# A change to a kernel

A Trainium2 kernel in raw Bass. Each change is traced through the code before it is run; then its result is given, and at the end why.

## The kernel

This version passes the check below.

~~~python
from contextlib import ExitStack
import concourse.bass as bass
from concourse import mybir
F32 = mybir.dt.float32
F32R = mybir.dt.float32r
ALU = mybir.AluOpType
ACT = mybir.ActivationFunctionType
AX_X = mybir.AxisListType.X
HALF = 64
QUAD = 32
QUADS = 4
GROUPS = 3
AHEAD = 11
EARLY = 6
LOW = -1e30
def xattn_ffn_kernel(nc, x, ctx_in, Wq, bq, Wk, bk, sign, scale, out):
    B, T, D = x.shape
    S = ctx_in.shape[1]
    STEPS = B // 2
    C = D // 128
    J = D // QUAD
    KT_N = 12
    Q = S // KT_N
    KPG = KT_N // GROUPS
    GK = KPG * Q
    R = HALF + T
    SCALE = float(D) ** -0.5
    EPS = 1e-5
    MAIN = Q // 16 * 16
    REST = Q - (QUADS - 1) * QUAD
    GAPS = QUAD - REST
    assert Q * KT_N == S and 96 < Q < 128 and T <= HALF and STEPS % 2 == 0 and 6 <= AHEAD <= J
    x_v = x.rearrange("(n b) t d -> n b t d", b=2)
    out_v = out.rearrange("(n b) t d -> n b t d", b=2)
    ctx_rows = ctx_in.rearrange("b s d -> (b s) d")
    with ExitStack() as stack:
        def sb(name, shape):
            return stack.enter_context(nc.sbuf_tensor(name, shape, F32))
        def sb_r(name, shape):
            return stack.enter_context(nc.sbuf_tensor(name, shape, F32R))
        def pb(name, shape):
            return stack.enter_context(nc.psum_tensor(name, shape, F32))
        def sem(name):
            return stack.enter_context(nc.semaphore(name))
        keys = [sb(f"keys{i}", [128, 2, KT_N, D]) for i in range(2)]
        turned = sb("turned", [128, J, 2, KT_N, QUAD])
        wk = keys[1][:, 0, 0:C, :]
        wq = keys[1][:, 1, 0:C, :]
        wqk = sb("wqk", [128, C, D])
        qbias = sb("qbias", [128, C])
        crep = sb("crep", [128, D])
        cconst = sb("cconst", [128, 1])
        smalls = sb("smalls", [128, 2 * C + 1])
        bqc = smalls[:, 0:C]
        bkc = smalls[:, C:2 * C]
        gain = smalls[:, 2 * C:2 * C + 1]
        bprod = sb("bprod", [128, C])
        bsum = sb("bsum", [128, 1])
        signs_high = sb_r("signs_high", [128, C, D])
        signs_low = sb_r("signs_low", [128, C, D])
        gabs = sb("gabs", [128, 1])
        gexp = sb("gexp", [128, 1])
        glog = sb("glog", [128, 1])
        softplus = sb("softplus", [128, 1])
        unused = sb("unused", [128, 1])
        ones = sb("ones", [128, 128])
        ident = sb("ident", [128, 128])
        minus_half = sb("minus_half", [128, 1])
        eps = sb("eps", [128, 1])
        x_norm = sb("x_norm", [128, D])
        x_res = sb("x_res", [128, D])
        xn = sb("xn", [128, D])
        xnT = sb("xnT", [128, C, 2, T])
        crow = [sb(f"crow{i}", [128, 1]) for i in range(2)]
        qT = sb("qT", [128, QUADS, C, 2, T])
        gmax = sb("gmax", [128, QUADS])
        smax = sb("smax", [128, 1])
        cmax = sb("cmax", [128, 1])
        ebias = sb("ebias", [128, 1])
        gsum = sb("gsum", [128, GROUPS])
        rsum = sb("rsum", [128, 1])
        rinv = sb("rinv", [128, 1])
        probs = sb("probs", [128, KT_N, 128])
        cprod = probs[:, 0:D // 128, :].rearrange("p k c -> p (k c)")
        probsT = sb("probsT", [128, KT_N, R])
        acc_k = probs[:, C:2 * C, :].rearrange("p k c -> p (k c)")
        acc_q = probs[:, 2 * C:3 * C, :].rearrange("p k c -> p (k c)")
        x1 = sb("x1", [128, D])
        x1n = sb("x1n", [128, D])
        signs = [x1, x1n] + [probsT[:, 6 * i:6 * i + 6, :].rearrange("p k r -> p (k r)")[:, 0:D] for i in range(2)]
        result = x1n
        x1nT_high = sb_r("x1nT_high", [128, C, R])
        x1nT_low = sb_r("x1nT_low", [128, C, R])
        xstat = sb("xstat", [128, 6])
        xmv = sb("xmv", [128, 2])
        xvar = sb("xvar", [128, 1])
        xrstd = sb("xrstd", [128, 1])
        ystat = sb("ystat", [128, 6])
        ymv = sb("ymv", [128, 2])
        yvar = sb("yvar", [128, 1])
        yrstd = sb("yrstd", [128, 1])
        ygain = [sb(f"ygain{i}", [128, 1]) for i in range(2)]
        scores = pb("scores", [128, QUADS, 512])
        bank_a = pb("bank_a", [128, 512])
        bank_b = pb("bank_b", [128, 512])
        bank_c = pb("bank_c", [128, 512])
        attended = pb("attended", [128, 512])
        w_loaded = [sem(f"w_loaded{i}") for i in range(2)]
        b_loaded = sem("b_loaded")
        sign_loaded = sem("sign_loaded")
        first_loaded = [sem(f"first_loaded{g}") for g in range(GROUPS)]
        keys_loaded = [sem(f"keys_loaded{i}") for i in range(2)]
        x_norm_loaded = sem("x_norm_loaded")
        x_res_loaded = sem("x_res_loaded")
        out_stored = sem("out_stored")
        consts_ready = sem("consts_ready")
        ident_zero = sem("ident_zero")
        x_zeroed = sem("x_zeroed")
        bprod_ready = sem("bprod_ready")
        bsum_ready = sem("bsum_ready")
        acc_k_ready = sem("acc_k_ready")
        acc_q_ready = sem("acc_q_ready")
        setup_mm = sem("setup_mm")
        wqk_copied = sem("wqk_copied")
        qbias_full = sem("qbias_full")
        qbias_ready = sem("qbias_ready")
        crep_full = sem("crep_full")
        crep_ready = sem("crep_ready")
        psum_set = sem("psum_set")
        gabs_ready = sem("gabs_ready")
        gexp_ready = sem("gexp_ready")
        glog_ready = sem("glog_ready")
        softplus_ready = sem("softplus_ready")
        signs_high_ready = sem("signs_high_ready")
        signs_split = sem("signs_split")
        turned_parts = sem("turned_parts")
        turned_ready = sem("turned_ready")
        turned_used = sem("turned_used")
        xstat_ready = sem("xstat_ready")
        xmv_ready = sem("xmv_ready")
        xvar_ready = sem("xvar_ready")
        xrstd_ready = sem("xrstd_ready")
        xn_ready = sem("xn_ready")
        crow_ready = sem("crow_ready")
        xT_full = sem("xT_full")
        xT_copied = sem("xT_copied")
        q_full = sem("q_full")
        q_copied = sem("q_copied")
        first_q_full = sem("first_q_full")
        first_q_copied = sem("first_q_copied")
        first_q_spread_act = sem("first_q_spread_act")
        first_q_spread_dve = sem("first_q_spread_dve")
        q_spread_act = sem("q_spread_act")
        gmax_ready = sem("gmax_ready")
        smax_ready = sem("smax_ready")
        cmax_ready = sem("cmax_ready")
        ebias_ready = sem("ebias_ready")
        exp_ready = sem("exp_ready")
        rsum_ready = sem("rsum_ready")
        rinv_ready = sem("rinv_ready")
        probsT_full = sem("probsT_full")
        probsT_copied = sem("probsT_copied")
        attended_group = sem("attended_group")
        x1_ready = sem("x1_ready")
        ystat_ready = sem("ystat_ready")
        ymv_ready = sem("ymv_ready")
        yvar_ready = sem("yvar_ready")
        yrstd_ready = sem("yrstd_ready")
        ygain_ready = sem("ygain_ready")
        x1n_ready = sem("x1n_ready")
        yT_full = sem("yT_full")
        y_high_ready = sem("y_high_ready")
        y_low_ready = sem("y_low_ready")
        ffn_full = sem("ffn_full")
        result_ready = sem("result_ready")
        last_y_full = sem("last_y_full")
        last_high_ready = sem("last_high_ready")
        last_ffn_full = sem("last_ffn_full")
        last_ready = sem("last_ready")
        block = stack.enter_context(nc.Block())
        def over_steps(engine, step):
            step(0, 0, 0)
            step(1, 1, 0)
            with engine.Fori(0, STEPS // 2 - 3) as i:
                step(i * 2 + 2, 0, i + 1)
                step(i * 2 + 3, 1, i + 1)
            for p in range(STEPS - 4, STEPS):
                step(p, p % 2, p // 2)
        def is_first(p):
            return isinstance(p, int) and p == 0
        def is_second(p):
            return isinstance(p, int) and p == 1
        def is_last(p, back=0):
            return isinstance(p, int) and p >= STEPS - 1 - back
        @block.sync
        def _(sp):
            def load_keys(p, par, g, loaded=None):
                for b in range(2):
                    dst = keys[par][:, b, KPG * g:KPG * (g + 1), :].rearrange("q k d -> q (k d)")
                    at = p * (2 * S) + (b * S + g * GK)
                    if is_last(p) and b == 1 and g == GROUPS - 1:
                        src = ctx_rows[at:at + GK, :].rearrange("(q k) d -> q (k d)", k=KPG)
                        sp.dma_start(dst[0:MAIN], src[0:MAIN]).then_inc(keys_loaded[par], 16)
                        sp.dma_start(dst[MAIN:Q], src[MAIN:Q]).then_inc(keys_loaded[par], 16)
                    else:
                        src = ctx_rows[bass.ds(at, 128 * KPG), :].rearrange("(q k) d -> q (k d)", k=KPG)
                        sp.dma_start(dst, src).then_inc(loaded or keys_loaded[par], 16)
            def load_x(p, dst, loaded):
                src = x_v[bass.ds(p, 1)].rearrange("n b t d -> (n b) t d")
                for b in range(2):
                    sp.dma_start(dst[b * HALF:b * HALF + T, :], src[b]).then_inc(loaded, 16)
            def store(p):
                dst = out_v[bass.ds(p, 1)].rearrange("n b t d -> (n b) t d")
                for b in range(2):
                    sp.dma_start(dst[b], result[b * HALF:b * HALF + T, :]).then_inc(out_stored, 16)
            for i in range(2):
                part = slice(i * C // 2, (i + 1) * C // 2)
                sp.dma_start(wk[:, part, :], Wk.rearrange("(p c) x -> p c x", c=C)[:, part, :]).then_inc(w_loaded[i], 16)
                sp.dma_start(wq[:, part, :], Wq.rearrange("(p c) x -> p c x", c=C)[:, part, :]).then_inc(w_loaded[i], 16)
            sp.wait_ge(x_zeroed, 2)
            load_x(0, x_norm, x_norm_loaded)
            for g in range(GROUPS):
                load_keys(0, 0, g, loaded=first_loaded[g])
            load_x(0, x_res, x_res_loaded)
            for c in range(C):
                sp.dma_start(signs[c][:, :], sign[c * 128:(c + 1) * 128, :]).then_inc(sign_loaded, 16)
            sp.wait_ge(xn_ready, 1)
            load_x(1, x_norm, x_norm_loaded)
            sp.wait_ge(setup_mm, C)
            sp.wait_ge(acc_k_ready, C)
            sp.wait_ge(acc_q_ready, C)
            for g in range(GROUPS):
                load_keys(1, 1, g)
            def step(p, par, half):
                if not is_first(p):
                    sp.wait_ge(x1_ready, p)
                    load_x(p, x_res, x_res_loaded)
                if is_first(p):
                    sp.wait_ge(xn_ready, 2)
                    load_x(2, x_norm, x_norm_loaded)
                else:
                    sp.wait_ge(result_ready, p)
                    store(p - 1)
                if not (is_first(p) or is_last(p, 2)):
                    sp.wait_ge(xn_ready, p + 3)
                    load_x(p + 3, x_norm, x_norm_loaded)
                if not is_last(p, 1):
                    for g in range(GROUPS):
                        sp.wait_ge(attended_group, p * GROUPS + g + 1)
                        load_keys(p + 2, par, g)
                        if is_first(p) and g == 0:
                            sp.wait_ge(xn_ready, 3)
                            load_x(3, x_norm, x_norm_loaded)
            over_steps(sp, step)
            for h in range(2):
                cols = slice(h * D // 2, (h + 1) * D // 2)
                sp.wait_ge(last_ready, h + 1)
                for b in range(2):
                    sp.dma_start(out_v[STEPS - 1, b][:, cols],
                                 result[b * HALF:b * HALF + T, cols]).then_inc(out_stored, 16)
            sp.wait_ge(out_stored, 32 * STEPS + 32)
        @block.gpsimd
        def _(pool):
            nc.gpsimd.memset(ones[:], 1.0).then_inc(consts_ready, 1)
            nc.gpsimd.memset(x_norm[:], 0.0).then_inc(x_zeroed, 1)
            nc.gpsimd.memset(x_res[:], 0.0).then_inc(x_zeroed, 1)
            nc.gpsimd.memset(ident[:], 0.0).then_inc(ident_zero, 1)
            nc.gpsimd.memset(minus_half[:], -0.5).then_inc(consts_ready, 1)
            nc.gpsimd.memset(eps[:], EPS).then_inc(consts_ready, 1)
            pool.wait_ge(ident_zero, 1)
            nc.gpsimd.affine_select(out=ident[:], in_=ident[:], compare_op=ALU.not_equal, fill=1.0, base=0,
                                    pattern=[[-1, 128]], channel_multiplier=1).then_inc(consts_ready, 1)
            pool.wait_ge(consts_ready, 3)
            def x_rstd(p):
                pool.wait_ge(xmv_ready, p + 1)
                nc.gpsimd.tensor_tensor(xvar[0:R, :], xmv[0:R, 1:2], eps[0:R, :], ALU.add).then_inc(xvar_ready, 1)
                pool.wait_ge(xvar_ready, p + 1)
                nc.gpsimd.tensor_tensor(xrstd[0:R, :], xvar[0:R, :], minus_half[0:R, :],
                                        ALU.pow).then_inc(xrstd_ready, 1)
            def y_gain(p, par):
                pool.wait_ge(ymv_ready, p + 1)
                nc.gpsimd.tensor_tensor(yvar[0:R, :], ymv[0:R, 1:2], eps[0:R, :], ALU.add).then_inc(yvar_ready, 1)
                pool.wait_ge(yvar_ready, p + 1)
                nc.gpsimd.tensor_tensor(yrstd[0:R, :], yvar[0:R, :], minus_half[0:R, :],
                                        ALU.pow).then_inc(yrstd_ready, 1)
                if is_first(p):
                    pool.wait_ge(softplus_ready, 1)
                pool.wait_ge(yrstd_ready, p + 1)
                nc.gpsimd.tensor_tensor(ygain[par][0:R, :], yrstd[0:R, :], softplus[0:R, :],
                                        ALU.mult).then_inc(ygain_ready, 1)
            x_rstd(0)
            x_rstd(1)
            def step(p, par, half):
                if not is_first(p):
                    y_gain(p - 1, 1 - par)
                if not is_last(p, 1):
                    x_rstd(p + 2)
            over_steps(pool, step)
            y_gain(STEPS - 1, 1)
        @block.scalar
        def _(act):
            def copy(out_ap, in_ap):
                return nc.scalar.activation(out_ap, in_ap, ACT.Copy)
            def x_copy(p, bank):
                act.wait_ge(xT_full, p + 1)
                copy(xnT[:, :, :, :], bank[:, :].rearrange("p (c b h) -> p c b h", c=C, b=2)[
                    :, :, :, 0:T]).then_inc(xT_copied, 1)
            def first_q_spread(yc):
                act.wait_ge(first_q_copied, yc + 1)
                for s in (1, 3):
                    for i in range(QUADS):
                        f = (i + s) % QUADS
                        copy(qT[QUAD * i:QUAD * (i + 1), s, yc, :, :],
                             qT[QUAD * f:QUAD * (f + 1), 0, yc, :, :]).then_inc(first_q_spread_act, 1)
            def q_spread_two(p):
                act.wait_ge(q_copied, p)
                for i in (0, 2):
                    f = (i + 2) % QUADS
                    copy(qT[QUAD * i:QUAD * (i + 2), 2, :, :, :],
                         qT[QUAD * f:QUAD * (f + 2), 0, :, :, :]).then_inc(q_spread_act, 1)
            def q_spread_odd(p):
                for s in (1, 3):
                    for i in range(QUADS):
                        f = (i + s) % QUADS
                        copy(qT[QUAD * i:QUAD * (i + 1), s, :, :, :],
                             qT[QUAD * f:QUAD * (f + 1), 0, :, :, :]).then_inc(q_spread_act, 1)
            def exps(p):
                act.wait_ge(ebias_ready, p + 1)
                for g in range(GROUPS):
                    nc.scalar.activation(
                        probs[0:R, KPG * g:KPG * (g + 1), :].rearrange("r k (i c) -> r i k c", c=QUAD),
                        scores[0:R, :, KPG * QUAD * g:KPG * QUAD * (g + 1)].rearrange("r i (k c) -> r i k c", c=QUAD),
                        ACT.Exp, bias=ebias[0:R, :], scale=1.0, accum_out=gsum[0:R, g:g + 1]).then_inc(exp_ready, 1)
            def probs_copy(p, g):
                bank = (bank_b[:, :], scores[:, 0, :], scores[:, 1, :])[g]
                act.wait_ge(probsT_full, p * GROUPS + g + 1)
                if is_first(p):
                    act.wait_ge(signs_split, C)
                copy(probsT[0:Q, KPG * g:KPG * (g + 1), :],
                     bank[0:Q, 0:KPG * R].rearrange("q (k r) -> q k r", r=R)).then_inc(probsT_copied, 1)
            def y_high(p):
                act.wait_ge(yT_full, p + 1)
                copy(x1nT_high[:, :, :],
                     bank_b[:, 0:C * R].rearrange("p (c r) -> p c r", c=C)).then_inc(y_high_ready, 1)
            act.dma_start(bqc, bq.rearrange("(p c) -> p c", c=C)).then_inc(b_loaded, 16)
            act.dma_start(bkc, bk.rearrange("(p c) -> p c", c=C)).then_inc(b_loaded, 16)
            act.dma_start(gain, scale.rearrange("(a b) -> a b", a=1).to_broadcast([128, 1])).then_inc(b_loaded, 16)
            act.wait_ge(gabs_ready, 1)
            nc.scalar.activation(gexp[:], gabs[:], ACT.Exp, scale=-1.0).then_inc(gexp_ready, 1)
            act.wait_ge(gexp_ready, 1)
            nc.scalar.activation(glog[:], gexp[:], ACT.Ln, bias=1.0).then_inc(glog_ready, 1)
            nc.scalar.activation(unused[:], gabs[:], ACT.Exp, scale=-1.0)
            x_copy(0, bank_a)
            for xc in range(C):
                act.wait_ge(setup_mm, xc + 1)
                nc.scalar.activation(wqk[:, xc, :], scores[:, xc, :], ACT.Copy, scale=SCALE).then_inc(wqk_copied, 1)
            for yc in range(C):
                first_q_spread(yc)
            act.wait_ge(crep_full, 1)
            nc.scalar.activation(crep[:], attended[:, :], ACT.Copy, scale=SCALE).then_inc(crep_ready, 1)
            act.wait_ge(sign_loaded, 64)
            for c in range(C):
                copy(signs_high[:, c, :], signs[c][:, :]).then_inc(signs_high_ready, 1)
            def step(p, par, half):
                if is_first(p) or is_second(p):
                    x_copy(p + 1, bank_a)
                if not is_first(p):
                    y_high(p - 1)
                exps(p)
                if not (is_first(p) or is_last(p)):
                    q_spread_two(p + 1)
                for g in range(GROUPS):
                    probs_copy(p, g)
                if is_first(p):
                    q_spread_two(p + 1)
                elif not is_last(p, 1):
                    x_copy(p + 2, bank_c)
                if not is_last(p):
                    q_spread_odd(p + 1)
            over_steps(act, step)
            for c in range(C):
                act.wait_ge(last_y_full, c + 1)
                copy(x1nT_high[:, c, :], scores[:, c, 0:R]).then_inc(last_high_ready, 1)
        @block.vector
        def _(dve):
            def turn(p, par, half, j):
                if not is_first(p):
                    dve.wait_ge(turned_used, (p - 1) * J + (j + 1))
                nc.vector.transpose(
                    turned[:, j, :, :, :].rearrange("p b k c -> p (b k) c"),
                    keys[par][:, :, :, QUAD * j:QUAD * (j + 1)].rearrange("p b k c -> p (b k) c")
                ).then_inc(turned_ready, 1)
            def turns(p, par, half, js):
                if js[0] == 0:
                    dve.wait_ge(keys_loaded[par], half * 96 + par * 96 + (16 if is_last(p) else 0))
                for j in js:
                    turn(p, par, half, j)
            def turn_thirds(g, n, j, done):
                ks = slice(KPG * g, KPG * (g + n))
                for b in range(2):
                    mm = nc.vector.transpose(turned[:, j, b, ks, :], keys[0][:, b, ks, QUAD * j:QUAD * (j + 1)])
                mm.then_inc(done, 1)
            def x_stats(p):
                dve.wait_ge(x_norm_loaded, p * 32 + 32)
                nc.vector.bn_stats(xstat[0:R, :], x_norm[0:R, :]).then_inc(xstat_ready, 1)
            def x_aggregate(p):
                nc.vector.bn_aggr(xmv[0:R, :], xstat[0:R, :]).then_inc(xmv_ready, 1)
            def x_normalise(p):
                dve.wait_ge(xrstd_ready, p + 1)
                if not is_first(p):
                    dve.wait_ge(xT_full, p)
                nc.vector.tensor_scalar(xn[0:R, :], x_norm[0:R, :], xmv[0:R, 0:1], xrstd[0:R, :],
                                        ALU.subtract, ALU.mult).then_inc(xn_ready, 1)
            FIRST_Q = (bank_c, attended, bank_a, bank_b)
            def first_q_add(yc):
                dve.wait_ge(first_q_full, yc + 1)
                if yc == 0:
                    dve.wait_ge(qbias_ready, 2)
                nc.vector.tensor_scalar(qT[:, 0, yc, :, :].rearrange("p b t -> p (b t)"), FIRST_Q[yc][:, 0:2 * T],
                                        qbias[:, yc:yc + 1], None, ALU.add).then_inc(first_q_copied, 1)
                dve.wait_ge(first_q_copied, yc + 1)
                for i in (0, 2):
                    f = (i + 2) % QUADS
                    nc.vector.tensor_copy(qT[QUAD * i:QUAD * (i + 2), 2, yc, :, :],
                                          qT[QUAD * f:QUAD * (f + 2), 0, yc, :, :]).then_inc(first_q_spread_dve, 1)
            def c_column(p, par, early=False):
                dve.wait_ge(xn_ready, p + 1)
                if not early:
                    dve.wait_ge(probsT_full, (p - 1) * GROUPS)
                nc.vector.tensor_tensor_reduce(out=cprod[0:R, :], in0=xn[0:R, :], in1=crep[0:R, :], scale=1.0,
                                               scalar=cconst[0:R, :], op0=ALU.mult, op1=ALU.add,
                                               accum_out=crow[par][0:R, :]).then_inc(crow_ready, 1)
            def q_add(p):
                dve.wait_ge(q_full, p)
                nc.vector.tensor_tensor(qT[:, 0, :, :, :].rearrange("p c b t -> p c (b t)"),
                                        bank_c[:, 0:C * 2 * T].rearrange("p (c n) -> p c n", c=C),
                                        qbias[:, :].rearrange("p (c o) -> p c o", o=1).to_broadcast([128, C, 2 * T]),
                                        ALU.add).then_inc(q_copied, 1)
            def softmax_bias(p, par):
                dve.wait_ge(turned_used, p * J + J)
                nc.vector.reduce_max(gmax[0:R, :], scores[0:R, :, 0:KT_N * QUAD], AX_X).then_inc(gmax_ready, 1)
                dve.wait_ge(gmax_ready, p + 1)
                nc.vector.reduce_max(smax[0:R, :], gmax[0:R, :], AX_X).then_inc(smax_ready, 1)
                dve.wait_ge(smax_ready, p + 1)
                dve.wait_ge(crow_ready, p + 1)
                nc.vector.tensor_tensor(cmax[0:R, :], smax[0:R, :], crow[par][0:R, :], ALU.add).then_inc(cmax_ready, 1)
                dve.wait_ge(cmax_ready, p + 1)
                nc.vector.tensor_tensor(ebias[0:R, :], crow[par][0:R, :], cmax[0:R, :],
                                        ALU.subtract).then_inc(ebias_ready, 1)
            def row_sums(p):
                dve.wait_ge(exp_ready, (p + 1) * GROUPS)
                nc.vector.reduce_sum(rsum[0:R, :], gsum[0:R, :], AX_X).then_inc(rsum_ready, 1)
                dve.wait_ge(rsum_ready, p + 1)
                nc.vector.reciprocal(rinv[0:R, :], rsum[0:R, :]).then_inc(rinv_ready, 1)
            def residual(p):
                dve.wait_ge(attended_group, p * GROUPS + GROUPS)
                dve.wait_ge(rinv_ready, p + 1)
                dve.wait_ge(x_res_loaded, p * 32 + 32)
                nc.vector.scalar_tensor_tensor(out=x1[0:R, :], in0=attended[0:R, :], scalar=rinv[0:R, :],
                                               in1=x_res[0:R, :], op0=ALU.mult, op1=ALU.add).then_inc(x1_ready, 1)
            def x1_stats(p):
                dve.wait_ge(x1_ready, p + 1)
                nc.vector.bn_stats(ystat[0:R, :], x1[0:R, :]).then_inc(ystat_ready, 1)
            def x1_aggregate(p):
                nc.vector.bn_aggr(ymv[0:R, :], ystat[0:R, :]).then_inc(ymv_ready, 1)
            def x1_centre(p):
                dve.wait_ge(ymv_ready, p + 1)
                if not is_first(p):
                    dve.wait_ge(yT_full, p)
                    dve.wait_ge(out_stored, p * 32)
                nc.vector.tensor_scalar(x1n[0:R, :], x1[0:R, :], ymv[0:R, 0:1], None,
                                        ALU.subtract).then_inc(x1n_ready, 1)
            def y_low(p):
                dve.wait_ge(y_high_ready, p + 1)
                nc.vector.tensor_tensor(x1nT_low[:, :, :], bank_b[:, 0:C * R].rearrange("p (c r) -> p c r", c=C),
                                        x1nT_high[:, :, :].bitcast(F32), ALU.subtract).then_inc(y_low_ready, 1)
            def finish(p, par):
                dve.wait_ge(ffn_full, p + 1)
                dve.wait_ge(yT_full, p + 1)
                dve.wait_ge(ygain_ready, p + 1)
                nc.vector.scalar_tensor_tensor(out=result[0:R, :], in0=bank_a[0:R, :], scalar=ygain[par][0:R, :],
                                               in1=x1[0:R, :], op0=ALU.mult, op1=ALU.add).then_inc(result_ready, 1)
            dve.wait_ge(b_loaded, 48)
            nc.vector.scalar_tensor_tensor(out=gabs[:], in0=gain, scalar=-1.0, in1=gain,
                                           op0=ALU.mult, op1=ALU.max).then_inc(gabs_ready, 1)
            nc.vector.tensor_tensor(bprod[:], bqc, bkc, ALU.mult).then_inc(bprod_ready, 1)
            def accumulate(acc, w, b, c, ready):
                if c == 0:
                    nc.vector.tensor_scalar(acc, w[:, c, :], b[:, c:c + 1], None, ALU.mult).then_inc(ready, 1)
                else:
                    dve.wait_ge(ready, c)
                    nc.vector.scalar_tensor_tensor(out=acc, in0=w[:, c, :], scalar=b[:, c:c + 1], in1=acc,
                                                   op0=ALU.mult, op1=ALU.add).then_inc(ready, 1)
            for i in range(2):
                dve.wait_ge(w_loaded[i], 32)
                for c in range(i * C // 2, (i + 1) * C // 2):
                    accumulate(acc_k, wk, bqc, c, acc_k_ready)
                    accumulate(acc_q, wq, bkc, c, acc_q_ready)
                if i == 0:
                    dve.wait_ge(bprod_ready, 1)
                    nc.vector.reduce_sum(bsum[:], bprod[:], AX_X).then_inc(bsum_ready, 1)
                    x_stats(0)
                    dve.wait_ge(xstat_ready, 1)
                    x_aggregate(0)
            x_normalise(0)
            dve.wait_ge(glog_ready, 1)
            nc.vector.scalar_tensor_tensor(out=softplus[:], in0=gain, scalar=0.0, in1=glog[:],
                                           op0=ALU.max, op1=ALU.add).then_inc(softplus_ready, 1)
            dve.wait_ge(first_loaded[0], 32)
            for j in range(J):
                turn_thirds(0, 1, j, turned_parts)
            dve.wait_ge(qbias_full, 1)
            nc.vector.tensor_scalar(qbias[:], bank_b[:, 16:16 + C], SCALE, None, ALU.mult).then_inc(qbias_ready, 1)
            nc.vector.tensor_scalar(cconst[:], bank_b[:, 16 + C:17 + C], SCALE, None, ALU.mult).then_inc(qbias_ready, 1)
            dve.wait_ge(wqk_copied, C)
            nc.vector.memset(
                scores[:, QUADS - 1, 0:KT_N * QUAD].rearrange("p (k c) -> p k c", c=QUAD)[:, :, REST:QUAD],
                LOW).then_inc(psum_set, 1)
            dve.wait_ge(first_loaded[1], 32)
            for j in range(EARLY):
                turn_thirds(1, 1, j, turned_parts)
                if j % 2 == 1:
                    first_q_add(j // 2)
            dve.wait_ge(first_loaded[2], 32)
            for j in range(EARLY):
                turn_thirds(2, 1, j, turned_ready)
                if j == 1:
                    for yc in range(EARLY // 2, C):
                        first_q_add(yc)
            for j in range(EARLY, J):
                turn_thirds(1, 2, j, turned_ready)
                if j == J - 4:
                    x_stats(1)
                    dve.wait_ge(xstat_ready, 2)
                if j == J - 3:
                    x_aggregate(1)
            dve.wait_ge(crep_ready, 1)
            c_column(0, 0, True)
            dve.wait_ge(crow_ready, 1)
            x_normalise(1)
            c_column(1, 1, True)
            def step(p, par, half):
                first, last = is_first(p), is_last(p)
                if not first:
                    residual(p - 1)
                    turns(p, par, half, (AHEAD,))
                    x1_stats(p - 1)
                    dve.wait_ge(ystat_ready, p)
                    turns(p, par, half, (AHEAD + 1,))
                    x1_aggregate(p - 1)
                    turns(p, par, half, (AHEAD + 2, AHEAD + 3))
                    x1_centre(p - 1)
                    if not is_last(p, 1):
                        x_stats(p + 2)
                        dve.wait_ge(xstat_ready, p + 3)
                    turns(p, par, half, range(AHEAD + 4, J))
                    if not is_last(p, 1):
                        x_aggregate(p + 2)
                softmax_bias(p, par)
                if not (first or is_last(p, 1)):
                    x_normalise(p + 2)
                if first:
                    dve.wait_ge(signs_high_ready, C)
                    for c in range(C):
                        nc.vector.tensor_tensor(signs_low[:, c, :], signs[c][:, :], signs_high[:, c, :].bitcast(F32),
                                                ALU.subtract).then_inc(signs_split, 1)
                else:
                    y_low(p - 1)
                if not last:
                    q_add(p + 1)
                if not first:
                    finish(p - 1, 1 - par)
                row_sums(p)
                nxt = (p + 1, 1 - par, half + par)
                if not last:
                    turns(*nxt, (0, 1, 2, 3))
                if first:
                    x_stats(2)
                    dve.wait_ge(xstat_ready, 3)
                if not last:
                    turns(*nxt, (4,))
                if first:
                    x_aggregate(2)
                if not last:
                    turns(*nxt, (5, 6))
                if first:
                    x_normalise(2)
                if not last:
                    turns(*nxt, (7,))
                if not is_last(p, 1):
                    c_column(p + 2, par)
                if not last:
                    turns(*nxt, range(8, AHEAD))
            over_steps(dve, step)
            p = STEPS - 1
            residual(p)
            x1_stats(p)
            dve.wait_ge(ystat_ready, p + 1)
            x1_aggregate(p)
            x1_centre(p)
            for c in range(C):
                dve.wait_ge(last_high_ready, c + 1)
                nc.vector.tensor_tensor(x1nT_low[:, c, :], scores[:, c, 0:R], x1nT_high[:, c, :].bitcast(F32),
                                        ALU.subtract).then_inc(y_low_ready, 1)
            dve.wait_ge(ygain_ready, STEPS)
            dve.wait_ge(last_y_full, C)
            for h in range(2):
                cols = slice(h * D // 2, (h + 1) * D // 2)
                dve.wait_ge(last_ffn_full, h + 1)
                nc.vector.scalar_tensor_tensor(out=result[0:R, cols], in0=(bank_a, bank_c)[h][0:R, 0:D // 2],
                                               scalar=ygain[1][0:R, :], in1=x1[0:R, cols],
                                               op0=ALU.mult, op1=ALU.add).then_inc(last_ready, 1)
        @block.tensor
        def _(pe):
            def transpose_x(p, bank):
                pe.wait_ge(xn_ready, p + 1)
                for c in range(C):
                    mm = pe.transpose(bank[:, c * 128:c * 128 + R], xn[0:R, c * 128:(c + 1) * 128], ident[0:R, 0:R])
                mm.then_inc(xT_full, 1)
            def transpose_y(p):
                pe.wait_ge(x1n_ready, p + 1)
                for c in range(C):
                    mm = pe.transpose(bank_b[:, c * R:(c + 1) * R], x1n[0:R, c * 128:(c + 1) * 128], ident[0:R, 0:R])
                mm.then_inc(yT_full, 1)
            def queries(p):
                pe.wait_ge(xT_copied, p + 1)
                for yc in range(C):
                    for xc in range(C):
                        mm = pe.matmul(bank_c[:, yc * 2 * T:(yc + 1) * 2 * T], wqk[:, xc, yc * 128:(yc + 1) * 128],
                                       xnT[:, xc, :, :], start=(xc == 0), stop=(xc == C - 1))
                mm.then_inc(q_full, 1)
            def first_queries():
                pe.wait_ge(xT_copied, 1)
                for yc, bank in enumerate((bank_c, attended, bank_a, bank_b)):
                    if yc == C - 1:
                        pe.wait_ge(qbias_ready, 2)
                    for xc in range(C):
                        mm = pe.matmul(bank[:, 0:2 * T], wqk[:, xc, yc * 128:(yc + 1) * 128], xnT[:, xc, :, :],
                                       start=(xc == 0), stop=(xc == C - 1))
                    mm.then_inc(first_q_full, 1)
            def transpose_probs(p):
                for g in range(GROUPS):
                    bank = (bank_b[:, :], scores[:, 0, :], scores[:, 1, :])[g]
                    pe.wait_ge(exp_ready, p * GROUPS + (1 if g == 0 else GROUPS))
                    for k in range(KPG):
                        mm = pe.transpose(bank[0:Q, k * R:(k + 1) * R], probs[0:R, KPG * g + k, 0:Q], ident[0:R, 0:R])
                    mm.then_inc(probsT_full, 1)
            def attend(p, par):
                if is_first(p):
                    pe.wait_ge(crep_ready, 1)
                else:
                    pe.wait_ge(x1_ready, p)
                for g in range(GROUPS):
                    pe.wait_ge(probsT_copied, p * GROUPS + g + 1)
                    if g == GROUPS - 1 and not is_first(p):
                        pe.wait_ge(result_ready, p)
                    for k in range(KPG * g, KPG * (g + 1)):
                        for b in range(2):
                            mm = pe.matmul(attended[b * HALF:b * HALF + T, :], probsT[0:Q, k, b * HALF:b * HALF + T],
                                           keys[par][0:Q, b, k, :], start=(k == 0), stop=(k == KT_N - 1))
                    mm.then_inc(attended_group, 1)
            def score(p):
                if is_first(p):
                    pe.wait_ge(turned_parts, J + EARLY)
                else:
                    pe.wait_ge(q_spread_act, p * 10)
                if not is_first(p):
                    pe.wait_ge(exp_ready, p * GROUPS)
                for j in range(J):
                    if is_first(p) and j % QUADS == 0:
                        pe.wait_ge(first_q_spread_act, 8 * (j // QUADS) + 8)
                        pe.wait_ge(first_q_spread_dve, 2 * (j // QUADS) + 2)
                    pe.wait_ge(turned_ready, p * J + j + 1)
                    for i in range(QUADS):
                        n = REST if i == QUADS - 1 else QUAD
                        rows = slice(QUAD * i, QUAD * (i + 1))
                        columns = scores[:, i, 0:KT_N * QUAD].rearrange("p (k c) -> p k c", c=QUAD)
                        for b in range(2):
                            mm = pe.matmul(columns[b * HALF:b * HALF + T, :, 0:n],
                                           qT[rows, (j - i) % QUADS, j // QUADS, b, :],
                                           turned[rows, j, b, :, 0:n], start=(j == 0), stop=(j == J - 1))
                    mm.then_inc(turned_used, 1)
            def feed_forward(p):
                pe.wait_ge(y_high_ready, p + 1)
                if is_first(p):
                    pe.wait_ge(signs_split, C)
                for c in range(C):
                    pe.matmul(bank_a[0:R, :], x1nT_high[:, c, :], signs_high[:, c, :], start=(c == 0), stop=False)
                    pe.matmul(bank_a[0:R, :], x1nT_high[:, c, :], signs_low[:, c, :], start=False, stop=False)
                pe.wait_ge(y_low_ready, p + 1)
                for c in range(C):
                    mm = pe.matmul(bank_a[0:R, :], x1nT_low[:, c, :], signs_high[:, c, :], start=False,
                                   stop=(c == C - 1))
                mm.then_inc(ffn_full, 1)
            def keep_warm(bank, times):
                for _ in range(times):
                    pe.matmul(bank[:, 0:128], ones[:, :], ones[:, :], start=True, stop=True)
            pe.wait_ge(consts_ready, 1)
            keep_warm(bank_a, 14)
            for dc in range(C):
                if dc == C - 1:
                    transpose_x(0, bank_a)
                if dc % (C // 2) == 0:
                    pe.wait_ge(w_loaded[dc // (C // 2)], 32)
                for xc in range(C):
                    mm = pe.matmul(scores[:, xc, :], wq[:, dc, xc * 128:(xc + 1) * 128], wk[:, dc, :],
                                   start=(dc == 0), stop=(dc == C - 1))
                    if dc == C - 1:
                        mm.then_inc(setup_mm, 1)
            pe.wait_ge(acc_k_ready, C)
            for yc in range(C):
                pe.matmul(bank_b[:, 16 + yc:17 + yc], acc_k[:, yc * 128:(yc + 1) * 128], ones[:, 0:1],
                          start=True, stop=True)
            pe.wait_ge(bsum_ready, 1)
            pe.matmul(bank_b[:, 16 + C:17 + C], ones[:, :], bsum[:, :], start=True, stop=True).then_inc(qbias_full, 1)
            pe.wait_ge(wqk_copied, C)
            first_queries()
            pe.wait_ge(acc_q_ready, C)
            pe.wait_ge(first_q_copied, 2)
            pe.matmul(attended[:, :], ones[:, :], acc_q, start=True, stop=True).then_inc(crep_full, 1)
            keep_warm(scores[:, 0, :], 5)
            pe.wait_ge(psum_set, 1)
            def step(p, par, half):
                first, last = is_first(p), is_last(p)
                score(p)
                if first or is_second(p):
                    transpose_x(p + 1, bank_a)
                if not first:
                    transpose_y(p - 1)
                if not last:
                    queries(p + 1)
                if not first:
                    feed_forward(p - 1)
                if not (first or is_last(p, 1)):
                    pe.wait_ge(q_copied, p + 1)
                    transpose_x(p + 2, bank_c)
                transpose_probs(p)
                attend(p, par)
            over_steps(pe, step)
            p = STEPS - 1
            keep_warm(bank_b, 9)
            pe.wait_ge(x1n_ready, p + 1)
            for c in range(C):
                pe.transpose(scores[:, c, 0:R], x1n[0:R, c * 128:(c + 1) * 128], ident[0:R, 0:R]).then_inc(last_y_full, 1)
            for h in range(2):
                bank, cols = (bank_a, bank_c)[h], slice(h * D // 2, (h + 1) * D // 2)
                for c in range(C):
                    if h == 0:
                        pe.wait_ge(last_high_ready, c + 1)
                    pe.matmul(bank[0:R, 0:D // 2], x1nT_high[:, c, :], signs_high[:, c, cols], start=(c == 0), stop=False)
                    pe.matmul(bank[0:R, 0:D // 2], x1nT_high[:, c, :], signs_low[:, c, cols], start=False, stop=False)
                for c in range(C):
                    if h == 0:
                        pe.wait_ge(y_low_ready, p + c + 1)
                    mm = pe.matmul(bank[0:R, 0:D // 2], x1nT_low[:, c, :], signs_high[:, c, cols], start=False,
                                   stop=(c == C - 1))
                mm.then_inc(last_ffn_full, 1)
_INS = ["x", "ctx_4096", "L0_xattn_Wq", "L0_xattn_bq", "L0_xattn_Wk", "L0_xattn_bk", "L0_ffn_sign", "L0_ffn_scale"]
def kernel(**inputs):
    import numpy as _np
    import concourse.bacc as _bacc
    from concourse import mybir as _mybir
    from concourse.bass_utils import run_bass_kernel_spmd as _run
    nc = _bacc.Bacc("TRN2", target_bir_lowering=False, num_devices=1)
    arrays, args = {}, []
    for name in _INS:
        a = _np.ascontiguousarray(inputs[name])
        if a.ndim == 0:
            a = a.reshape(1)
        arrays[f"in_{name}"] = a
        args.append(nc.dram_tensor(f"in_{name}", a.shape, _mybir.dt.from_np(a.dtype), kind="ExternalInput").ap())
    args.append(nc.dram_tensor("out_0", inputs["x"].shape, _mybir.dt.from_np(_np.dtype("float32")),
                               kind="ExternalOutput").ap())
    xattn_ffn_kernel(nc, *args)
    r = _run(nc, [arrays], core_ids=[0])
    return r.results[0]["out_0"]
~~~

## The check

Each version is built for the chip and then run in the instruction-level simulator with its race detector on. The run must end, and the outputs must be finite and agree with the reference within bounds. A version can fail by a data race, a semaphore race, a deadlock, NaN or inf, wrong values, a read of memory that it has not written, or a refusal by the build. The simulator fills memory that was never written with NaN and refuses most reads of bytes that still belong to an earlier tile. The race detector takes semaphore waits and drains, with what follows from them, as order. Queue order serves between TensorE's matmuls and transposes, except in the row-tile case below; on another engine it does not order a compute instruction's write after an earlier compute instruction's read, whatever the distance. It also counts as data races, when nothing orders them, two engines on one PSUM bank and 32-partition quadrant, reads included; two matmuls from different row tiles of one tiling mode into one bank and quadrant; and two Pool instructions in which different Q7 cores both read or both write the same 16 partitions, the cores being counted from each operand's start partition. A wait on an engine's compute instruction covers its earlier compute instructions. Most reads of SBUF or PSUM bytes last written under another tensor's name are refused, padding included.

## Change 1, to the kernel above

~~~diff
--- before.py
+++ after.py
@@ -63,13 +63,13 @@
         glog = sb("glog", [128, 1])
         softplus = sb("softplus", [128, 1])
         unused = sb("unused", [128, 1])
-        ones = sb("ones", [128, 128])
         ident = sb("ident", [128, 128])
         minus_half = sb("minus_half", [128, 1])
         eps = sb("eps", [128, 1])
         x_norm = sb("x_norm", [128, D])
         x_res = sb("x_res", [128, D])
         xn = sb("xn", [128, D])
+        xn_turned = sb("xn_turned", [128, C, QUADS, QUAD])
         xnT = sb("xnT", [128, C, 2, T])
         crow = [sb(f"crow{i}", [128, 1]) for i in range(2)]
         qT = sb("qT", [128, QUADS, C, 2, T])
@@ -81,6 +81,7 @@
         rsum = sb("rsum", [128, 1])
         rinv = sb("rinv", [128, 1])
         probs = sb("probs", [128, KT_N, 128])
+        ones = probs[:, 0, :]
         cprod = probs[:, 0:D // 128, :].rearrange("p k c -> p (k c)")
         probsT = sb("probsT", [128, KT_N, R])
         acc_k = probs[:, C:2 * C, :].rearrange("p k c -> p (k c)")
@@ -141,6 +142,9 @@
         xvar_ready = sem("xvar_ready")
         xrstd_ready = sem("xrstd_ready")
         xn_ready = sem("xn_ready")
+        xn_cleared = sem("xn_cleared")
+        xn_turned_ready = sem("xn_turned_ready")
+        x_spread = sem("x_spread")
         crow_ready = sem("crow_ready")
         xT_full = sem("xT_full")
         xT_copied = sem("xT_copied")
@@ -261,9 +265,10 @@
             sp.wait_ge(out_stored, 32 * STEPS + 32)
         @block.gpsimd
         def _(pool):
-            nc.gpsimd.memset(ones[:], 1.0).then_inc(consts_ready, 1)
+            nc.gpsimd.memset(ones, 1.0).then_inc(consts_ready, 1)
             nc.gpsimd.memset(x_norm[:], 0.0).then_inc(x_zeroed, 1)
             nc.gpsimd.memset(x_res[:], 0.0).then_inc(x_zeroed, 1)
+            nc.gpsimd.memset(xn[:], 0.0).then_inc(xn_cleared, 1)
             nc.gpsimd.memset(ident[:], 0.0).then_inc(ident_zero, 1)
             nc.gpsimd.memset(minus_half[:], -0.5).then_inc(consts_ready, 1)
             nc.gpsimd.memset(eps[:], EPS).then_inc(consts_ready, 1)
@@ -305,6 +310,14 @@
                 act.wait_ge(xT_full, p + 1)
                 copy(xnT[:, :, :, :], bank[:, :].rearrange("p (c b h) -> p c b h", c=C, b=2)[
                     :, :, :, 0:T]).then_inc(xT_copied, 1)
+            def x_to_quadrants(p):
+                act.wait_ge(xn_turned_ready, p - 1)
+                for i in range(QUADS):
+                    b, t = i // 2, i % 2 * QUAD
+                    n = min(QUAD, T - t)
+                    for f in range(QUADS):
+                        copy(xnT[QUAD * f:QUAD * (f + 1), :, b, t:t + n],
+                             xn_turned[QUAD * i:QUAD * (i + 1), :, f, 0:n]).then_inc(x_spread, 1)
             def first_q_spread(yc):
                 act.wait_ge(first_q_copied, yc + 1)
                 for s in (1, 3):
@@ -362,9 +375,9 @@
             for c in range(C):
                 copy(signs_high[:, c, :], signs[c][:, :]).then_inc(signs_high_ready, 1)
             def step(p, par, half):
-                if is_first(p) or is_second(p):
+                if is_first(p):
                     x_copy(p + 1, bank_a)
-                if not is_first(p):
+                else:
                     y_high(p - 1)
                 exps(p)
                 if not (is_first(p) or is_last(p)):
@@ -373,10 +386,10 @@
                     probs_copy(p, g)
                 if is_first(p):
                     q_spread_two(p + 1)
-                elif not is_last(p, 1):
-                    x_copy(p + 2, bank_c)
                 if not is_last(p):
                     q_spread_odd(p + 1)
+                if not is_last(p, 1):
+                    x_to_quadrants(p + 2)
             over_steps(act, step)
             for c in range(C):
                 act.wait_ge(last_y_full, c + 1)
@@ -407,10 +420,18 @@
                 nc.vector.bn_aggr(xmv[0:R, :], xstat[0:R, :]).then_inc(xmv_ready, 1)
             def x_normalise(p):
                 dve.wait_ge(xrstd_ready, p + 1)
-                if not is_first(p):
-                    dve.wait_ge(xT_full, p)
+                if isinstance(p, int) and p <= 2:
+                    dve.wait_ge(xT_full, p) if p else dve.wait_ge(xn_cleared, 1)
+                else:
+                    dve.wait_ge(xn_turned_ready, p - 2)
                 nc.vector.tensor_scalar(xn[0:R, :], x_norm[0:R, :], xmv[0:R, 0:1], xrstd[0:R, :],
                                         ALU.subtract, ALU.mult).then_inc(xn_ready, 1)
+            def x_turn(p):
+                dve.wait_ge(xn_ready, p + 1)
+                if not (isinstance(p, int) and p <= 2):
+                    dve.wait_ge(x_spread, (p - 2) * (QUADS * QUADS))
+                nc.vector.transpose(xn_turned[:, :, :, :].rearrange("p c f r -> p (c f) r"),
+                                    xn[:, :].rearrange("p (c r) -> p c r", r=QUAD)).then_inc(xn_turned_ready, 1)
             FIRST_Q = (bank_c, attended, bank_a, bank_b)
             def first_q_add(yc):
                 dve.wait_ge(first_q_full, yc + 1)
@@ -559,6 +580,7 @@
                 softmax_bias(p, par)
                 if not (first or is_last(p, 1)):
                     x_normalise(p + 2)
+                    x_turn(p + 2)
                 if first:
                     dve.wait_ge(signs_high_ready, C)
                     for c in range(C):
@@ -585,6 +607,7 @@
                     turns(*nxt, (5, 6))
                 if first:
                     x_normalise(2)
+                    x_turn(2)
                 if not last:
                     turns(*nxt, (7,))
                 if not is_last(p, 1):
@@ -623,7 +646,10 @@
                     mm = pe.transpose(bank_b[:, c * R:(c + 1) * R], x1n[0:R, c * 128:(c + 1) * 128], ident[0:R, 0:R])
                 mm.then_inc(yT_full, 1)
             def queries(p):
-                pe.wait_ge(xT_copied, p + 1)
+                if is_second(p):
+                    pe.wait_ge(xT_copied, 2)
+                else:
+                    pe.wait_ge(x_spread, (p - 1) * (QUADS * QUADS))
                 for yc in range(C):
                     for xc in range(C):
                         mm = pe.matmul(bank_c[:, yc * 2 * T:(yc + 1) * 2 * T], wqk[:, xc, yc * 128:(yc + 1) * 128],
@@ -692,11 +718,11 @@
                     mm = pe.matmul(bank_a[0:R, :], x1nT_low[:, c, :], signs_high[:, c, :], start=False,
                                    stop=(c == C - 1))
                 mm.then_inc(ffn_full, 1)
-            def keep_warm(bank, times):
+            def keep_warm(bank, times, what):
                 for _ in range(times):
-                    pe.matmul(bank[:, 0:128], ones[:, :], ones[:, :], start=True, stop=True)
+                    pe.matmul(bank[:, 0:128], what[:, :], what[:, :], start=True, stop=True)
             pe.wait_ge(consts_ready, 1)
-            keep_warm(bank_a, 14)
+            keep_warm(bank_a, 14, ones)
             for dc in range(C):
                 if dc == C - 1:
                     transpose_x(0, bank_a)
@@ -718,27 +744,24 @@
             pe.wait_ge(acc_q_ready, C)
             pe.wait_ge(first_q_copied, 2)
             pe.matmul(attended[:, :], ones[:, :], acc_q, start=True, stop=True).then_inc(crep_full, 1)
-            keep_warm(scores[:, 0, :], 5)
+            keep_warm(scores[:, 0, :], 5, ident)
             pe.wait_ge(psum_set, 1)
             def step(p, par, half):
                 first, last = is_first(p), is_last(p)
                 score(p)
-                if first or is_second(p):
-                    transpose_x(p + 1, bank_a)
+                if first:
+                    transpose_x(1, bank_a)
                 if not first:
                     transpose_y(p - 1)
                 if not last:
                     queries(p + 1)
                 if not first:
                     feed_forward(p - 1)
-                if not (first or is_last(p, 1)):
-                    pe.wait_ge(q_copied, p + 1)
-                    transpose_x(p + 2, bank_c)
                 transpose_probs(p)
                 attend(p, par)
             over_steps(pe, step)
             p = STEPS - 1
-            keep_warm(bank_b, 9)
+            keep_warm(bank_b, 9, ident)
             pe.wait_ge(x1n_ready, p + 1)
             for c in range(C):
                 pe.transpose(scores[:, c, 0:R], x1n[0:R, c * 128:(c + 1) * 128], ident[0:R, 0:R]).then_inc(last_y_full, 1)
~~~

### Trace

1. The hunks, in order.
 - Hunk 1 drops the separate `ones` and adds `xn_turned` [128, C, 4, 32].
 - Hunk 2 makes `ones` the view `probs[:, 0, :]`.
 - Hunk 3 adds semaphores `xn_cleared`, `xn_turned_ready`, `x_spread`.
 - Hunk 4 has Pool memset the `ones` view and all of `xn`.
 - Hunk 5 adds ACT `x_to_quadrants`, 16 copies `xn_turned` → `xnT`.
 - Hunks 6 and 7: ACT keeps `x_copy` only at p=0 and ends each step but the last two with `x_to_quadrants(p + 2)`.
 - Hunk 8: `x_normalise` gets new waits, and `x_turn` is a DVE 32×32 transpose.
 - Hunks 9 and 10 call `x_turn` after `x_normalise`.
 - Hunk 11: `queries` waits on `x_spread`.
 - Hunks 12 and 13: `keep_warm` takes its operand, with `ident` for the later uses. PE drops `transpose_x(p + 2, bank_c)` with its `q_copied` wait, and the bank_a transpose in step 1.

2. Space. `acc_q` fills one 512-column bank, so D=512, C=4, J=16. Bytes per partition: keys 98304, turned 49152, wqk 8192, crep 2048, signs 16384, x_norm/x_res/xn 6144, probs 6144, x1/x1n 4096, ident 512, xn_turned 2048. That is 193024. Then xnT+qT = 160T and probsT + x1nT = 80(64+T), giving 198144 + 240T. The small tensors add 248 bytes, or about 1 KiB if each is padded to 32. The limit is about 208 KiB. It fits up to about T=60 packed, or about T=56 padded. T is not printed. The zeroing of `x_norm` and the `HALF` spacing point to T below 64, so the total stays a small risk rather than a finding.

3. `ones` over `probs`. Does anything overwrite it while PE reads it? Its last PE read is `pe.matmul(attended[:, :], ones[:, :], acc_q, ...).then_inc(crep_full, 1)`. The first overwrite is `cprod` in `c_column(0, 0, True)`, after `dve.wait_ge(crep_ready, 1)`, and ACT raises that after `crep_full`. The qbias matmuls come earlier on PE. `acc_k` and `acc_q` are probs slots 4..7 and 8..11, disjoint from slot 0. The first PE read follows `pe.wait_ge(consts_ready, 1)`, the first Pool increment. Closed.

4. `ident` in `keep_warm(scores[:, 0, :], 5, ident)`: is it ready? PE passed `transpose_x(0)`, which waits `xn_ready` ≥ 1. DVE waited `xrstd_ready`, a Pool result issued after `affine_select`. Ready. Bank 0's gap rows T..63 now hold 0/1 values instead of 128, and those rows are never stored. Bank 3's LOW columns are untouched.

5. First write of `xn`. The transpose reads all 128 rows while normalise writes 0:R. The Pool memset writes every row, and `x_normalise(0)` waits `xn_cleared` ≥ 1. DVE is thus ordered behind it for rows R:128 too. Rows T..63 come from zeroed `x_norm` and are finite.

6. Transpose mapping. `xn_turned[32i+a, c, f, r]` = `xn[32i+r, 128c+32f+a]`. The copy sends quadrant i to `xnT[32f+a, c, b, t+r]` with b=i//2, t=32(i%2). Row 32i+r equals 64b+t+r, and the feature within chunk c is 32f+a, as `transpose_x` gave. n is 32, then T−32. This needs T>32, which the printed code does not prove. For T=50 the widths are 32 and 18. Shapes are [32,4,n] on both sides. ACT reads and writes SBUF at partitions 0/32/64/96, as any lane engine may with these 32-partition operands. The DVE transpose works within 32×32 blocks, as the Trainium skill states in its VectorE page, and that is exactly what is used.

7. `x_normalise` WAR. p=1 waits `xT_full` 1, and `crow_ready` 1 covers `c_column(0)`. p=2 waits `xT_full` 2, so PE's last read of `xn` is done. p=3 in step 1 waits `xn_turned_ready` 1, raised by `x_turn(2)`. Generally p−2 is the count after `x_turn(p−1)`. The reader `c_column(p−1)` was issued before `softmax_bias`, whose wait on `gmax_ready` (a later DVE instruction) covers it. For p=2, `c_column(1)` precedes step 0's softmax waits. Closed.

8. `xn_turned` reuse. `x_turn(3)` waits `x_spread` 16, the copies of `x_to_quadrants(2)`. `x_turn(4)` waits 32. In general (p−2)·16 matches p−2 sets. RAW into the transpose is `xn_ready` ≥ p+1. ACT waits `xn_turned_ready` ≥ p−1: 1 for p=2, 2 for p=3. All exact.

9. `xnT` reuse. Could ACT in step p overwrite `xnT` while `queries(p+1)` reads it? `q_spread_two(p + 1)` precedes it and waits `q_copied` ≥ p+1. DVE raises that after `q_full` ≥ p+1. So the reads are complete, in step 0 as well. The WAW against `x_copy(1)` follows through `xT_copied` 2 and `queries(1)`. Closed.

10. `queries` counts. Step 0: `is_second(1)` gives `xT_copied` 2, from `x_copy(0)` and `x_copy(1)`. Step 1: `queries(2)` waits 16. Step 5: `queries(6)` waits 80, sets 2..6. At STEPS−2, `queries(STEPS−1)` waits (STEPS−2)·16, sets 2..STEPS−1. Nothing is left short.

11. The removed `pe.wait_ge(q_copied, p + 1)`: is bank_c still protected from PE writing during `q_add(p)`? `queries(p+1)` follows `score(p)`, whose wait is `q_spread_act` ≥ 10p. ACT makes 2+8 increments per step after waiting `q_copied` ≥ p. For step 0, `first_q_spread_dve` ≥ 8 covers the `first_q_add` reads. The tail's bank_c use follows `score(STEPS−1)`. Closed.

12. bank_a in step 1. ACT's `x_copy(1)` reads it and `feed_forward(0)` writes it. PE waited `xT_copied` 2 in `queries(1)`. Later, `attend` waits `result_ready` before the next feed_forward. Closed.

13. Did ACT's old `xT_full` wait protect `x1nT_high`? `y_high(p−1)` overwrites what `feed_forward(p−2)` read in step p−1. ACT in step p−1 waited `probsT_full`, and those transposes follow that feed_forward on PE. MATMULs complete in program order. `y_low` is covered by `finish(p−2)` waiting `ffn_full`. Closed.

14. Cycles. Step 0: DVE reaches `x_turn(2)` after `xT_full` 2, and PE transposes x(1) right after score(0). ACT then spreads at its end. Step 1: PE's `queries(2)` needs only that spread. DVE's `x_turn(3)` needs `x_spread` 16, also from step 0. ACT's `x_to_quadrants(3)` needs `x_turn(3)`, issued before DVE's `y_low(0)`. `y_low(0)` needs `y_high(0)`, at ACT's step start. Middle steps repeat this. In the last two steps both `x_turn` and `x_to_quadrants` are skipped by `is_last(p, 1)`. No cycle.

15. Weighing. Every count and reuse closes. The riskiest new access is ACT's rewrite of `xnT` in `x_to_quadrants`, closed by `act.wait_ge(q_copied, p)` inside `q_spread_two`. Next is the lost bank_c guard, closed by `pe.wait_ge(q_spread_act, p * 10)`. What remains is the unprinted T, for space and for T>32. The forecast is a pass.

Verdict before the run: it passes the check (chance of passing: 87 in 100).

### Result

The version passed the check. It also gave the right result on a Trainium2 chip.

## Why change 1 passed

A near version failed with a data race:

~~~text
RaceCondition: Serialization hazard (Pool instruction with Q7 core 6 writing SBUF partitions 96-111 then Pool instruction with Q7 core 0 writing SBUF partitions 96-111): the earlier instruction is Pool instruction #7 and engine Pool is only synchronized with Pool instructions through #4 when the current instruction issues; two Q7 cores both reading, or both writing, the same 16 SBUF partitions at the same time can corrupt data and hang the Pool engine (seen on trn2 hardware). Make the Pool engine wait for the earlier instruction's completion before it issues the current one.
Earlier instruction:
[cut]
~~~

From that version to this one:

~~~diff
--- before.py
+++ after.py
@@ -269,5 +269,5 @@
             nc.gpsimd.memset(x_norm[:], 0.0).then_inc(x_zeroed, 1)
             nc.gpsimd.memset(x_res[:], 0.0).then_inc(x_zeroed, 1)
-            nc.gpsimd.memset(xn[(QUADS - 1) * QUAD:128, :], 0.0).then_inc(xn_cleared, 1)
+            nc.gpsimd.memset(xn[:], 0.0).then_inc(xn_cleared, 1)
             nc.gpsimd.memset(ident[:], 0.0).then_inc(ident_zero, 1)
             nc.gpsimd.memset(minus_half[:], -0.5).then_inc(consts_ready, 1)
~~~

The place easiest to break is the new Pool memset of `xn`. It is issued between `nc.gpsimd.memset(x_res[:], 0.0)` and `nc.gpsimd.memset(ident[:], 0.0)`, with no Pool wait between them. The deciding rule comes from the message: two Q7 cores must not both write the same 16 partitions in Pool instructions that nothing orders. The cores are counted from each operand's start partition.

`nc.gpsimd.memset(xn[:], 0.0)` starts at partition 0. Core 6 therefore serves partitions 96-111 in this memset and in its full-height neighbours alike, and every other core keeps its own 16 as well.

The near version wrote `xn[(QUADS - 1) * QUAD:128, :]`, which starts at 96, so core 0 wrote partitions 96-111. The message names core 6 and then core 0 on those partitions, with Pool synchronized only through #4 while the earlier instruction is #7. That earlier instruction is likely the `x_res` memset; the printed part does not name the pair.

The full memset also gives the 128-row `x_turn` defined bytes in the rows from R up, and `dve.wait_ge(xn_cleared, 1)` orders the first `x_normalise` after it. The rest of the pipeline holds by `x_spread`, `xn_turned_ready` and `q_copied`, whose counts match the loops.

The trace in hindsight. The forecast was right. Steps 7 to 11 and 14 decided it, closing the reuse of `xn`, `xn_turned`, `xnT` and bank_c and the order of the waits. One risk was left out: step 5 checked the `xn` memset for coverage and for its order before DVE, but never which Q7 cores write which partitions beside the neighbouring memsets, and that is where the near version failed. Steps 2 and 6 left T open because it is not printed. The accepted build settles the space doubt, and the right result settles the doubt over T>32 for the tested shape.

To carry over. When a Pool memset is added among other Pool instructions with no wait between them, compare the operands' start partitions: a slice starting at 96 puts core 0 on partitions that core 6 serves in a full-height memset.
